# A change to a kernel

A Trainium2 kernel in raw Bass for eight cores. Each change is traced through the code before it is run; then its result is given, and at the end why.

## The kernel

This version passes the check below. Parts that the changes do not touch are left out, as marked.

~~~python
import os
from contextlib import ExitStack
import numpy as np
import ml_dtypes
import concourse.bass as bass
import concourse.mybir as mybir
from concourse.bass_utils import run_bass_kernel_spmd
F32 = mybir.dt.float32
BF16 = mybir.dt.bfloat16
F8 = mybir.dt.float8e4
AF = mybir.ActivationFunctionType
ALU = mybir.AluOpType
# ... lines 13 to 15 left out
D = 1024
FF = 4096
P = 128
# ... lines 19 to 38 left out
def _consts():
    bf = ml_dtypes.bfloat16
    blk = np.zeros((P, P), dtype=np.float32)
# ... lines 42 to 54 left out
    def wait_ge(self, sem, val):
        if val <= 0 or self.met.get(sem.name, 0) >= val:
            return
        self.met[sem.name] = val
        self.e.wait_ge(sem, val)
class Turns:
    def __init__(self):
        self.at = {}
        self.used = 0
    def fill(self, key):
        self.at[key] = len(self.at)
# ... lines 66 to 86 left out
    B, S, Dm = x.shape
# ... lines 88 to 106 left out
def emit_all(nc, stack):
    K = Ctx()
    S = Sems()
    K.S = S
    K.stack = stack
    K.nc = nc
    K.pe, K.ve, K.se = Eng(nc.tensor), Eng(nc.vector), Eng(nc.scalar)
    K.sp, K.gp = Eng(nc.sync), Eng(nc.gpsimd)
    K.T0, K.T1 = Turns(), Turns()
    K.x_in = nc.dram_tensor("x_in", [2, 2048, D], F32, kind="ExternalInput")
    K.x_out = nc.dram_tensor("x_out", [2, 2048, D], F32, kind="ExternalOutput")
    K.W = {k: nc.dram_tensor(k, dev_shape(k, s), F32, kind="ExternalInput")
# ... lines 119 to 123 left out
    K.s_xn0 = nc.dram_tensor("s_xn0", [NT, P, D], BF16)
    K.s_of = nc.dram_tensor("s_of", [NT, P, D], BF16)
    K.s_xn1 = nc.dram_tensor("s_xn1", [NT, P, D], BF16)
    K.s_q1 = nc.dram_tensor("s_q1", [NT, P, D], BF16)
    K.s_x1 = nc.dram_tensor("s_x1", [NT, P, D], F32)
    K.s_x2 = nc.dram_tensor("s_x2", [NT, P, D], F32)
    K.s_w1t = [nc.dram_tensor(f"s_w1t{i}", [32, P, D], F8) for i in (0, 1)]
    K.s_w2t = [nc.dram_tensor(f"s_w2t{i}", [32, P, D], F8) for i in (0, 1)]
    K.s_wT = {k: nc.dram_tensor("s_" + k + "T", [8, P, D], BF16) for k in ATTN1}
    K.ps = stack.enter_context(nc.psum_tensor("ps", [P, 4096], F32))
    def sb(name, shape, dt):
        return stack.enter_context(nc.sbuf_tensor(name, shape, dt))
    def sem(name):
        return stack.enter_context(nc.semaphore(name))
    K.ident = sb("ident", [P, P], BF16)
    K.mask = sb("mask", [P, P], BF16)
    K.blk = sb("blk", [P, P], BF16)
    K.ones = sb("ones", [P, P], F32)
    K.onesb = sb("onesb", [P, 64], BF16)
    K.epsc = sb("epsc", [P, 1], F32)
    K.nbg = sb("nbg", [P, 8], F32)
    K.b1c0 = sb("b1c0", [P, 32], F32)
    K.sums = sb("sums", [P, 64], F32)
    K.psum2 = sb("psum2", [P, 2], F32)
    K.ws = [sb(f"ws{i}", [P, 2], F32) for i in (0, 1)]
    K.th = sb("th", [P, 2], F32)
    K.thn = sb("thn", [P, 2], F32)
    K.s1all = sb("s1all", [P, NT], F32)
    S.c_ld = sem("c_ld")
    S.ph = sem("ph")
    S.t0, S.t0e = sem("t0_full"), sem("t0_free")
    S.t1, S.t1e = sem("t1_full"), sem("t1_free")
    S.wl = [sem(f"wn_ld{i}") for i in range(6)]
    S.stg = [sem(f"stage_st{i}") for i in range(4)]
    S.p_abs = sem("prep_abs")
    S.p_sum = sem("prep_sum")
    S.p_tern = sem("prep_tern")
    K.phase = 0
    K.wl_val = {}
    K.wl_cnt = [0] * 5
    K.stg_base = [0] * 4
# ... lines 165 to 175 left out
    K.n_c = 7 * 16
    S.c_rdy = sem("c_rdy")
# ... lines 178 to 193 left out
    S = K.S
# ... lines 195 to 201 left out
def bank(K, b, n=1):
    return K.ps[:, b * 512:(b + n) * 512]
def t16(K, b, dt):
    return K.ps[:, b * 512:(b + 1) * 512].bitcast(dt)
# ... lines 206 to 208 left out
        mm = K.nc.tensor.matmul(bank(K, b0 + i), K.ones[0:1, :], row[:, i * 512:(i + 1) * 512],
                                start=True, stop=True)
# ... lines 211 to 213 left out
def by_tile(ap, t):
    return ap.rearrange("p (t j c) -> p t j c", t=t, j=8)
def prep_buffers(K, sk, tag, nw):
    nc = K.nc
    K.nw = nw
    K.wn = [sk.enter_context(nc.sbuf_tensor(f"wn{tag}{i}", [P, D], F32)) for i in range(nw)]
    K.below = [sk.enter_context(nc.sbuf_tensor(f"below{tag}{i}", [P, D], BF16)) for i in (0, 1)]
    K.tern = [sk.enter_context(nc.sbuf_tensor(f"tern{tag}{i}", [P, D], F8)) for i in range(4)]
def prep_load_wn(K, L, n):
    gp, S = K.gp, K.S
# ... lines 224 to 231 left out
    K.wl_val[(L, n)] = (s, K.wl_cnt[s] + 16)
# ... lines 233 to 245 left out
    ve, S, v = K.ve, K.S, K.nc.vector
# ... lines 247 to 259 left out
    ve, S, v = K.ve, K.S, K.nc.vector
# ... lines 261 to 268 left out
def prep_store(K, L, m):
    gp, S = K.gp, K.S
# ... lines 271 to 274 left out
def phase1(K):
    S, nc = K.S, K.nc
    with ExitStack() as sk:
        def sb(name, shape, dt):
            return sk.enter_context(nc.sbuf_tensor(name, shape, dt))
        def sem(name):
            return K.stack.enter_context(nc.semaphore(name))
        K.wproj = [sb("w" + c, [P, 8 * D], BF16) for c in "gvkq"]
        K.xt = [sb(f"xt{i}", [P, 2 * D], F32) for i in (0, 1)]
        K.xtok = [sb(f"xtok{i}", [P, D], BF16) for i in (0, 1)]
        K.xnb = [sb(f"xnb{i}", [P, 2 * D], BF16) for i in (0, 1)]
        K.kfm = [sb(f"kfm{i}", [P, 2 * D], BF16) for i in (0, 1)]
        K.qfm = [sb(f"qfm{i}", [P, 2 * D], BF16) for i in (0, 1)]
        K.vtok = [sb(f"vtok{i}", [P, 2 * D], BF16) for i in (0, 1)]
        K.ktok = [sb(f"ktok{i}", [P, 2 * D], BF16) for i in (0, 1)]
        K.G2 = [sb(f"G2{i}", [P, 2 * D], BF16) for i in (0, 1)]
        K.F = sb("F", [P, 2 * D], BF16)
        K.vtfm = sb("vtfm", [P, 2 * D], BF16)
        K.spg = [sb(f"spg{i}", [P, 512], F32) for i in (0, 1)]
        K.cs = [sb(f"cs{i}", [P, 513], F32) for i in (0, 1)]
        K.sm = [sb(f"sm{i}", [P, 4], F32) for i in (0, 1)]
        K.Tb = [sb(f"Tb{i}", [P, 16], F32) for i in (0, 1)]
        K.ees = sb("ees", [P, 16], F32)
        K.EE = [sb(f"EE{i}", [P, 16], F32) for i in (0, 1)]
        K.At = [sb(f"At{i}", [P, D], BF16) for i in (0, 1)]
        K.Wst = sb("Wst", [P, D], BF16)
        K.WT = sb("WT", [P, D], BF16)
        K.of = [sb(f"of{i}", [P, D], BF16) for i in (0, 1)]
        K.bn = sb("bn", [P, 24], F32)
        K.mv = sb("mv", [P, 4], F32)
        K.rl = sb("rl", [P, 2], F32)
        K.rstd = sb("rstd", [P, 2], F32)
        K.nb = sb("nb", [P, 2], F32)
        prep_buffers(K, sk, "a", 3)
        S.x_ld = [sem(f"x_ld{i}") for i in (0, 1)]
        S.xn_st = [sem(f"xn_st{i}") for i in (0, 1)]
        S.of_st = [sem(f"of_st{i}") for i in (0, 1)]
        S.wp_ld = [sem(f"wp_ld{i}") for i in range(4)]
        S.p_grp, S.a_h, S.v_h = sem("proj_done"), sem("proj_act"), sem("proj_ve")
        S.a_sp, S.v_cc, S.a_f = sem("softplus"), sem("gate_cc"), sem("gate_f")
        S.v_ee, S.a_ee = sem("ee_sum"), sem("ee_exp")
        S.v_st, S.a_rs, S.v_nb, S.a_xn = (sem("ln_stats"), sem("ln_rstd"),
                                          sem("ln_nb"), sem("ln_xn"))
        S.p_s, S.v_s = sem("score_done"), sem("score_mask")
        S.p_o, S.v_o = sem("out_done"), sem("out_gate")
        S.p_p, S.v_w = sem("state_done"), sem("state_decay")
        K.pcnt = {}
# ... lines 322 to 327 left out
        K.pcnt[(NB, 0)] = n
# ... lines 329 to 333 left out
        K.stg_base = [256] * 4
# ... lines 335 to 346 left out
def p1_pe(K):
    pe, S, t = K.pe, K.S, K.nc.tensor
    for it in range(-1, NB + 1):
        for g in range(16):
            if 0 <= it < NB:
# ... lines 352 to 355 left out
                xb = by_tile(K.xnb[it % 2], 2)
# ... lines 357 to 367 left out
            if it + 1 < NB and g in (5, 7):
# ... lines 369 to 372 left out
                ps = t16(K, 6, BF16)
# ... lines 374 to 377 left out
            if 0 <= it < NB and g in (9, 10, 13, 14):
# ... lines 379 to 381 left out
                if g < 12:
                    pe.wait_ge(S.v_h, 4 * (it + 1))
                    src = K.vtfm
                else:
                    pe.wait_ge(S.a_h, 12 * it + 8)
                    src = K.kfm[it % 2]
                ps = t16(K, 7, BF16)
# ... lines 389 to 394 left out
def p1_pe_chunk(K, b, c, r):
    pe, S, t = K.pe, K.S, K.nc.tensor
    ck = 2 * b + c
    kf, qf = K.kfm[b % 2], K.qfm[b % 2]
    if r in (0, 2):
# ... lines 400 to 403 left out
        for jj in range(4):
            col = (4 * h + jj) * 256 + c * P
            for par in (0, 1):
                rows = slice(par * 64, par * 64 + 64)
# ... lines 408 to 411 left out
    if r in (2, 4):
# ... lines 413 to 420 left out
        at = K.At[oh % 2]
        for jj in range(4):
            j = 4 * h + jj
            outs = [bank(K, 4)[par * 64:par * 64 + 64, jj * P:(jj + 1) * P] for par in (0, 1)]
# ... lines 425 to 451 left out
    if r == 6 and not p1_last(b, c):
# ... lines 453 to 455 left out
        ps = t16(K, 6, BF16)
# ... lines 457 to 460 left out
    S, g = K.S, K.nc.gpsimd
# ... lines 462 to 473 left out
    se, S, a = K.se, K.S, K.nc.scalar
# ... lines 475 to 541 left out
def p1_ve(K):
    ve, S, v = K.ve, K.S, K.nc.vector
# ... lines 544 to 547 left out
    for it in range(-1, NB + 1):
        lb = it + 1
        for g in range(16):
# ... lines 551 to 576 left out
            if lb < NB and g in (5, 7):
# ... lines 578 to 581 left out
                v.tensor_copy(K.xnb[lb % 2][:, tl * D:(tl + 1) * D],
                              t16(K, 6, BF16)).then_inc(S.t0e, 1)
# ... lines 584 to 590 left out
def p1_ve_gate(K, it, g):
    ve, S, v = K.ve, K.S, K.nc.vector
# ... lines 593 to 599 left out
    v.scalar_tensor_tensor(
# ... lines 601 to 603 left out
        ALU.mult, ALU.add).then_inc(S.v_cc, 1)
# ... lines 605 to 610 left out
def p1_ve_chunk(K, b, c, r):
    ve, S, v = K.ve, K.S, K.nc.vector
    ck = 2 * b + c
    if r in (0, 2):
# ... lines 615 to 617 left out
        v.tensor_tensor(K.At[sh % 2].ap().rearrange("p (h t) -> p h t", h=8),
                        bank(K, 2, 2).rearrange("p (h t) -> p h t", h=8),
                        K.mask.ap().unsqueeze(1).broadcast_to([P, 8, P]),
                        ALU.mult).then_inc(S.v_s, 1)
    if r in (2, 4):
# ... lines 623 to 628 left out
        v.tensor_tensor(K.of[ck % 2][:, h * 512:(h + 1) * 512].rearrange("p (j t) -> p j t", j=4),
                        bank(K, 4).rearrange("p (j t) -> p j t", j=4),
                        g2[:, 4 * h:4 * h + 4, c * P:(c + 1) * P],
                        ALU.mult).then_inc(S.v_o, 1)
    if r in (4, 5) and not p1_last(b, c):
# ... lines 634 to 637 left out
        v.tensor_tensor(K.Wst[:, h * 512:(h + 1) * 512].rearrange("p (j t) -> p j t", j=4),
                        bank(K, 5).rearrange("p (j t) -> p j t", j=4),
                        ee[:, 8 * c + 4 * h:8 * c + 4 * h + 4].unsqueeze(2).broadcast_to([P, 4, P]),
                        ALU.mult).then_inc(S.v_w, 1)
    if r == 6 and not p1_last(b, c):
        k = K.T0.take(("wt", b, c))
        ve.wait_ge(S.t0, k + 1)
        v.tensor_tensor(K.WT.ap().rearrange("p (j t) -> p j t", j=8),
                        t16(K, 6, BF16).rearrange("p (j t) -> p j t", j=8),
                        K.blk.ap().unsqueeze(1).broadcast_to([P, 8, P]),
                        ALU.mult).then_inc(S.t0e, 1)
def p1_sp(K):
    sp, S, s = K.sp, K.S, K.nc.sync
    x = K.x_in.ap().rearrange("b (n t p) d -> (b n) p t d", t=2, p=P)
    for it in range(-1, NB + 1):
# ... lines 653 to 662 left out
        if it + 1 < NB:
            n = it + 1
            sp.wait_ge(S.t0e, K.T0.at[("x", n, 1)] + 1)
# ... lines 666 to 675 left out
def phase2(K):
    S, nc = K.S, K.nc
    with ExitStack() as sk:
        def sb(name, shape, dt):
            return sk.enter_context(nc.sbuf_tensor(name, shape, dt))
        def sem(name):
            return K.stack.enter_context(nc.semaphore(name))
# ... lines 683 to 726 left out
def p2_pe(K):
    pe, S, t = K.pe, K.S, K.nc.tensor
    for n in range(NF + 1):
        for ft in range(32):
            h = 32 * n + ft
            if n < NF:
# ... lines 733 to 735 left out
                xb = by_tile(K.xnB[n % 2], 4)
# ... lines 737 to 741 left out
            if n >= 1 and ft >= 8 and ft % 6 in (2, 3) and ft < 28:
                tl = 4 * (n - 1) + (ft - 8) // 6
                if ft % 6 == 2:
# ... lines 745 to 747 left out
                    ps = t16(K, 6, BF16)
# ... lines 749 to 752 left out
                else:
# ... lines 754 to 756 left out
                    ps = t16(K, 7, BF16)
# ... lines 758 to 765 left out
        for tt in range(4):
            u = 4 * n + tt
            b0 = 2 + 2 * (u % 2)
# ... lines 769 to 785 left out
def p2_gp(K):
    S, gp, g = K.S, K.gp, K.nc.gpsimd
    g.dma_start(K.wo.ap().rearrange("p (j e) -> p j e", j=8),
                K.W["L0_attn_Wo"].ap().rearrange("(j p) e -> p j e", p=P)).then_inc(S.wo_ld, 16)
    for i in range(64):
        prep_load_wn(K, 1, i)
        if i % 2 == 0:
            k = i // 2
            g.dma_start(K.s_wT[ATTN1[k // 8]].ap()[k % 8],
                        K.W[ATTN1[k // 8]].ap()[k % 8]).then_inc(S.wT_cv, 16)
# ... lines 796 to 801 left out
    for i in range(4):
        gp.wait_ge(S.stg[i], K.stg_base[i] + 16 * 16)
    gp.wait_ge(S.wT_cv, 16 * 32)
def p2_se(K):
    se, S, a = K.se, K.S, K.nc.scalar
    for n in range(NF + 1):
        for ft in range(32):
# ... lines 809 to 818 left out
            if n >= 1 and ft >= 5 and ft < 29:
                if ft % 6 == 5 and ft < 24:
                    tl = 4 * (n - 1) + ft // 6
                    se.wait_ge(S.v_xc, tl + 1)
                    if tl >= 1:
                        se.wait_ge(S.t1, K.T1.at[("x1", tl - 1)] + 1)
                    a.activation(K.xn1[:], K.xc[:], AF.Identity,
                                 scale=K.rs2[:, tl % 4:tl % 4 + 1]).then_inc(S.a_x1, 1)
                if ft % 6 == 4 and ft >= 10:
# ... lines 828 to 831 left out
                    a.activation(K.xst[tl % 2][:], t16(K, 7, BF16), AF.Copy).then_inc(S.t1e, 1)
# ... lines 833 to 835 left out
def p2_ve(K):
    ve, S, v = K.ve, K.S, K.nc.vector
    mv = K.mv2.ap().rearrange("p (t s) -> p t s", t=4)
    for n in range(NF + 1):
        for ft in range(32):
            if n >= 1 and ft == 3:
                ve.wait_ge(S.a_sd, n)
                v.reciprocal(K.rs2[:], K.std[:])
                v.drain()
            if n >= 1 and ft % 6 == 4 and ft < 24:
# ... lines 846 to 855 left out
                v.tensor_scalar(K.qm[:, 1:2], K.qm[:, 0:1], rs, 1e-5, ALU.mult, ALU.max)
                v.drain()
                v.reciprocal(K.qm[:, 2:3], K.qm[:, 1:2])
                v.tensor_scalar_mul(K.s1all[:, tl:tl + 1], K.qm[:, 1:2], 1.0 / 127.0)
                v.drain()
                v.tensor_scalar(K.qm[:, 3:4], K.qm[:, 2:3], rs, 127.0, ALU.mult, ALU.mult)
                v.drain()
                if tl >= 1:
                    ve.wait_ge(S.t0, K.T0.at[("q", tl - 1)] + 1)
                ve.wait_ge(S.x1_st[i], 16 * n)
                v.tensor_scalar(K.xr[i][:], K.xc[:], K.qm[:, 3:4], RND, ALU.mult, ALU.add)
# ... lines 867 to 869 left out
            if n >= 1 and ft >= 9 and ft % 6 == 3 and ft < 28:
# ... lines 871 to 874 left out
                v.tensor_copy(K.qst[tl % 2][:], t16(K, 6, BF16)).then_inc(S.t0e, 1)
            if n < NF and ft >= 28:
                tt = ft - 28
                ve.wait_ge(S.xr_ld[tt], 16 * (n + 1))
                v.tensor_tensor(K.xr[tt][:], K.xr[tt][:], K.b2bc[:], ALU.add)
# ... lines 880 to 883 left out
        for tt in range(4):
            u = 4 * n + tt
            ve.wait_ge(S.p_f2, u + 1)
            v.drain()
            v.tensor_tensor(K.xr[tt][:], K.xr[tt][:], bank(K, 2 + 2 * (u % 2), 2),
                            ALU.add).then_inc(S.v_acc, 1)
            v.drain()
            for q in (0, 1):
                v.bn_stats(K.bn2[:, tt * 12 + q * 6:tt * 12 + (q + 1) * 6],
                           K.xr[tt][:, q * 512:(q + 1) * 512])
            v.drain()
            v.bn_aggr(mv[:, tt, :], K.bn2[:, tt * 12:(tt + 1) * 12])
            if n >= 4 and tt < 3:
                for i in range(4 if tt == 2 else 6):
                    prep_tern(K, 1, 16 * (n - 4) + 6 * tt + i)
        v.drain().then_inc(S.v_mv, 1)
def p2_sp(K):
    sp, S, s = K.sp, K.S, K.nc.sync
    x = K.x_in.ap().rearrange("b (t p) d -> (b t) p d", p=P)
    def load_w(dst, src, q, done):
        s.dma_start(dst[:, q * 4 * D:(q + 1) * 4 * D].rearrange("p (t c) -> p t c", t=4),
                    src.ap()[4 * q:4 * q + 4].rearrange("t p c -> p t c")).then_inc(done[q], 16)
# ... lines 906 to 909 left out
    s.dma_start(K.b2row[:], K.W["L0_ffn_b2"].ap().rearrange("(o f) -> o f", o=1)).then_inc(S.b2_ld, 16)
# ... lines 911 to 913 left out
    for n in range(NF + 1):
        for ft in range(32):
# ... lines 916 to 924 left out
            if n < NF and ft in (6, 12, 18, 24):
                tt = ft // 6 - 1
                sp.wait_ge(S.v_q, 4 * (n - 1) + tt + 1)
                sp.wait_ge(S.x1_st[tt], 16 * n)
                s.dma_start(K.xr[tt][:], x[4 * n + tt]).then_inc(S.xr_ld[tt], 16)
            if n >= 1 and ft >= 10 and ft < 30 and ft % 6 in (4, 5):
                tl = 4 * (n - 1) + (ft - 10) // 6
                if ft % 6 == 4:
                    sp.wait_ge(S.t0e, K.T0.at[("q", tl)] + 1)
                    s.dma_start(K.s_q1.ap()[tl], K.qst[tl % 2][:]).then_inc(S.q_st[tl % 2], 16)
                else:
                    sp.wait_ge(S.t1e, K.T1.at[("x1", tl)] + 1)
                    s.dma_start(K.s_xn1.ap()[tl], K.xst[tl % 2][:]).then_inc(S.xs_st[tl % 2], 16)
        if n == NF:
            break
        for tt in range(4):
            u = 4 * n + tt
            sp.wait_ge(S.v_acc, u + 1)
            s.dma_start(K.s_x1.ap()[u], K.xr[tt][:]).then_inc(S.x1_st[tt], 16)
    for i in range(4):
        sp.wait_ge(S.x1_st[i], 16 * NF)
# ... lines 946 to 1001 stand in the diff
        def sb(name, shape, dt):
# ... lines 1003 to 1025 stand in the diff
        K.xh = [sb(f"xh{i}_", [P, 512], F32) for i in range(NXH)]
        K.nxs = sb("nxs", [P, 1], F32)
        K.xsr = sb("xsr", [1, 1], F32)
        K.xeps = sb("xeps", [P, 1], F32)
        S.wk_ld = [sem(f"wk_ld{i}") for i in (0, 1)]
# ... lines 1031 to 1037 stand in the diff
        S.v_od, S.v_pr, S.v_at = sem("o_copied"), sem("o_prod"), sem("attn_done")
        S.xh_ld = [sem(f"xh_ld{i}") for i in range(NXH)]
        S.x2_st = [sem(f"x2_st{i}") for i in range(NXH)]
        p3_plan(K)
        p3_pe(K)
# ... lines 1043 to 1051 stand in the diff
    t.matmul(bank(K, 5)[:, 0:1], K.ones[0:1, :], K.xsr[:], start=True,
             stop=True).then_inc(S.p_nx, 1)
    pe.wait_ge(S.v_nx, 1)
# ... lines 1055 to 1102 stand in the diff
    f = K.F[g]
    bk = 6 + f % 2
# ... lines 1105 to 1147 stand in the diff
    p3_se_norm(K, 0)
    for i in range(NS):
        se.wait_ge(S.p_qk, i + 1)
        if i >= NP:
            se.wait_ge(S.p_av, i - NP + 1)
        a.activation(K.Pr[i % NP][:], bank(K, 2 * (i % 2), 2), AF.Exp,
                     bias=-14.0, scale=0.125).then_inc(S.a_ex, 1)
        if i % 256 == 64 * 3 + 46 and i < 768:
            p3_se_norm(K, i // 256 + 1)
def p3_se_norm(K, half):
    se, S, a = K.se, K.S, K.nc.scalar
    se.wait_ge(S.v_ssq, 16 * (half + 1))
    a.activation(K.lsq[:], K.ssq[:], AF.Ln, bias=K.xeps[:])
    a.drain()
    se.wait_ge(S.v_ut, 8 * half)
    a.activation(K.rsv[:], K.lsq[:], AF.Exp, scale=-0.5).then_inc(S.a_rsv, 1)
# ... lines 1164 to 1169 stand in the diff
    for g in K.pro:
        p3_ve_take(K, g)
# ... lines 1172 to 1187 stand in the diff
    half, pp = divmod(u, 4)
# ... lines 1189 to 1198 stand in the diff
    u, qc = divmod(m, 4)
    ve.wait_ge(S.p_av, 16 * (m + 1))
# ... lines 1201 to 1208 stand in the diff
    f = K.F[g]
    ps = bank(K, 6 + f % 2)
    ve.wait_ge(S.p_f, f + 1)
    if kind in "KQ":
        ve.wait_ge(S.p_qk, 64 * (u - 1))
        dst = (K.kT if kind == "K" else K.qT)[u % 2]
        v.tensor_copy(dst[:, n * 512:(n + 1) * 512], ps).then_inc(S.v_fe, 1)
# ... lines 1216 to 1236 stand in the diff
                      t16(K, 6 + f % 2, BF16)).then_inc(S.v_fe, 1)
    elif kind == "W":
        k = 32 * u + n
        ve.wait_ge(S.xh_ld[k % NXH], 16 * (k // NXH + 1))
        v.tensor_tensor(K.xh[k % NXH][:], K.xh[k % NXH][:], ps, ALU.add).then_inc(S.v_fe, 1)
# ... lines 1242 to 1259 stand in the diff
    def load_wv(half):
        s.dma_start(K.wvT.ap().rearrange("p (i c) -> p i c", i=4),
                    K.s_wT["L1_attn_Wv"].ap()[4 * (half % 2):4 * (half % 2) + 4]
                    .rearrange("i p c -> p i c")).then_inc(S.wv_ld, 16)
    s.dma_start(K.xsr[:], K.W["L1_attn_xsa_scale"].ap().rearrange("(o f) -> o f", o=1)
                ).then_inc(S.nx_ld, 16)
    load_x(0)
    load_wv(0)
    for n in (1, 2, 3):
        load_x(n)
    load_kq(0)
    load_kq(1)
# ... lines 1272 to 1290 stand in the diff
        if kind == "W":
            p3_sp_half(K, 32 * u + n, True)
            if 32 * u + n + NXH < 64:
# ... lines 1294 to 1299 stand in the diff
    cols = slice(hf * 512, (hf + 1) * 512)
    if out:
        sp.wait_ge(S.v_fe, K.F[("W", k // 32, k % 32)] + 1)
        s.dma_start(K.s_x2.ap()[tl][:, cols], K.xh[k % NXH][:]).then_inc(S.x2_st[k % NXH], 16)
    else:
        sp.wait_ge(S.x2_st[k % NXH], 16 * (k // NXH))
        s.dma_start(K.xh[k % NXH][:], K.s_x1.ap()[tl][:, cols]).then_inc(S.xh_ld[k % NXH], 16)
def phase4(K):
    S, nc = K.S, K.nc
    with ExitStack() as sk:
        def sb(name, shape, dt):
            return sk.enter_context(nc.sbuf_tensor(name, shape, dt))
        def sem(name):
            return K.stack.enter_context(nc.semaphore(name))
        K.u1 = sb("u1", [P, 32 * D], F8)
        K.u2 = sb("u2", [P, 32 * D], F8)
        K.q1 = [sb(f"q1{i}", [P, D], BF16) for i in range(3)]
        K.x2 = [sb(f"x2{i}", [P, D], F32) for i in range(3)]
        K.h4 = [sb(f"h4{i}", [P, FF], BF16) for i in (0, 1)]
# ... lines 1319 to 1346 left out
def p4_pe(K):
    pe, S, t = K.pe, K.S, K.nc.tensor
    w1 = K.u1.ap().rearrange("p (i j r) -> p i j r", i=32, j=8)
    for it in range(NT + 1):
        for fc in range(8):
            n = 8 * it + fc
            if it < NT:
# ... lines 1354 to 1356 left out
                for j in range(8):
                    mm = t.matmul(bank(K, n % 2).rearrange("p (a b) -> p a b", a=4),
# ... lines 1359 to 1361 left out
            if it >= 1 and fc % 2 == 1:
# ... lines 1363 to 1365 left out
                if q % 2 == 0:
                    k = K.T0.fill(("h", it - 1, q))
                    pe.wait_ge(S.t0e, k)
                    ps = t16(K, 6, BF16)
                else:
                    k = K.T1.fill(("h", it - 1, q))
                    pe.wait_ge(S.t1e, k)
                    ps = t16(K, 7, BF16)
                for j in range(8):
                    mm = t.transpose(ps[:, j * P:(j + 1) * P],
                                     hh[:, (8 * q + j) * P:(8 * q + j + 1) * P], K.ident[:])
                mm.then_inc(S.t0 if q % 2 == 0 else S.t1, 1)
        if it >= 1:
            u = it - 1
            pe.wait_ge(S.v_o4, u - 1)
            b0 = 2 + 2 * (u % 2)
            for ft in range(32):
                q = ft // 8
                pe.wait_ge(S.t1e if q % 2 else S.t0e,
                           (K.T1 if q % 2 else K.T0).at[("h", u, q)] + 1)
                pe.wait_ge(S.w2_ld[ft // 4], 32)
                for hf in (0, 1):
                    mm = t.matmul(bank(K, b0 + hf), K.q2[:, ft * P:(ft + 1) * P],
                                  K.u2[:, ft * D + hf * 512:ft * D + (hf + 1) * 512],
                                  start=ft == 0, stop=ft == 31)
            mm.then_inc(S.p_o4, 1)
def p4_se(K):
    se, S, a = K.se, K.S, K.nc.scalar
    for it in range(NT + 1):
        for fc in range(8):
            n = 8 * it + fc
            if it < NT:
                se.wait_ge(S.v_z, n + 1)
                if it >= 2:
                    se.wait_ge(S.t0, K.T0.at[("h", it - 2, 2)] + 1)
                    se.wait_ge(S.t1, K.T1.at[("h", it - 2, 3)] + 1)
                a.activation(K.h4[it % 2][:, fc * 512:(fc + 1) * 512], K.z[n % 2][:],
                             AF.Gelu).then_inc(S.a_g4, 1)
            if it >= 1 and fc in (3, 7):
# ... lines 1405 to 1407 left out
                a.activation(K.q2[:, q * D:(q + 1) * D], t16(K, 7, BF16),
                             AF.Copy).then_inc(S.t1e, 1)
def p4_ve(K):
# ... lines 1411 to 1413 left out
    for it in range(NT + 1):
# ... lines 1415 to 1417 left out
        for fc in range(8):
            n = 8 * it + fc
            if it < NT:
                ve.wait_ge(S.p_g4, n + 1)
                ve.wait_ge(S.a_g4, n - 1)
                v.scalar_tensor_tensor(K.z[n % 2][:], bank(K, n % 2), K.s1w[:, it:it + 1],
                                       K.b1bc[:, fc * 512:(fc + 1) * 512],
                                       ALU.mult, ALU.add).then_inc(S.v_z, 1)
                if fc >= 1:
                    p4_ve_max(K, it, fc - 1)
            if it >= 1 and fc in (1, 5):
# ... lines 1429 to 1431 left out
                v.tensor_copy(K.q2[:, q * D:(q + 1) * D], t16(K, 6, BF16)).then_inc(S.t0e, 1)
        if it < NT:
# ... lines 1434 to 1444 left out
            for q in range(4):
                cols = slice(q * D, (q + 1) * D)
# ... lines 1447 to 1450 left out
        if it >= 1:
            u = it - 1
            ve.wait_ge(S.p_o4, u + 1)
            b0 = 2 + 2 * (u % 2)
            v.scalar_tensor_tensor(K.x2[u % 3][:], bank(K, b0, 2), K.s2[u % 2][:],
                                   K.x2[u % 3][:], ALU.mult, ALU.add).then_inc(S.v_o4, 1)
# ... lines 1457 to 1460 left out
def p4_sp(K):
    sp, S, s = K.sp, K.S, K.nc.sync
    xo = K.x_out.ap().rearrange("b (t p) d -> (b t) p d", p=P)
    def load_u(dst, src, q, done):
        s.dma_start(dst[:, q * 4 * D:(q + 1) * 4 * D].rearrange("p (t c) -> p t c", t=4),
                    src.ap()[4 * q:4 * q + 4].rearrange("t p c -> p t c")).then_inc(done[q], 16)
# ... lines 1467 to 1490 left out
~~~

## The check

Each version is built for the chip and then run in the instruction-level simulator with its race detector on. The run must end, and the outputs must be finite and agree with the reference within bounds. A version can fail by a data race, a semaphore race, a deadlock, NaN or inf, wrong values, a read of memory that it has not written, or a refusal by the build. The simulator fills memory that was never written with NaN and refuses most reads of bytes that still belong to an earlier tile.

## Change 1, to the kernel above

~~~diff
--- before.py
+++ after.py
@@ -946,56 +946,43 @@
     for i in (0, 1):
         sp.wait_ge(S.q_st[i], 16 * NT // 2)
         sp.wait_ge(S.xs_st[i], 16 * NT // 2)
-LAG = 2
-NP = 6
+NP = 7
 NU = 16
 NS = NU * 64
 NXH = 4
+NAT = 9
 def p3_plan(K):
-    K.wins = []
-    for m in range(64):
-        K.wins.append([])
+    K.slots = [[] for m in range(256)]
+    K.pro = [("V", 0, t) for t in range(16)] + [(c, 0, k) for k in range(4) for c in "KQ"]
+    K.tail = [("W", 1, t) for t in range(16, 24)] + [("D", 63, 0)]
+    K.tail += [("W", 1, t) for t in range(24, 32)]
     for u in range(NU):
-        b, p = divmod(u, 8)
-        g = [("U", u, 0), ("U", u, 1)]
-        if p in (2, 3, 6, 7) and u < 14:
-            half = (u + 2) // 4
-            g += [("V", half, 8 * (p % 2) + t) for t in range(8)]
+        p = u % 4
+        turns = [("U", u, 0), ("U", u, 1)]
+        values, outs, kq = [], [], []
+        if p >= 2 and u < 14:
+            values = [("V", (u + 2) // 4, 8 * (p - 2) + t) for t in range(8)]
         if u < 15:
-            g += [(c, u + 1, k) for k in range(4) for c in "KQ"]
+            kq = [(c, u + 1, k) for k in range(4) for c in "KQ"]
         if u in (8, 9):
-            g += [("W", 0, 16 * (u - 8) + t) for t in range(16)]
-        sizes = {2: (2, 0, 0, 0), 10: (3, 3, 3, 1), 18: (5, 5, 6, 2), 26: (7, 7, 7, 5)}[len(g)]
-        for c in range(4):
-            K.wins[4 * u + c], g = g[:sizes[c]], g[sizes[c]:]
-    K.wins[62] = [("W", 1, t) for t in range(8)]
-    K.wins[63] = [("W", 1, t) for t in range(8, 16)]
-    K.pro = [("V", 0, t) for t in range(16)] + [(c, 0, k) for k in range(4) for c in "KQ"]
-    K.F = {}
-    for g in K.pro:
-        K.F[g] = len(K.F)
-    for m in range(64):
-        if m >= 1:
-            K.F[("D", m - 1, 0)] = len(K.F)
-        for g in K.wins[m]:
-            K.F[g] = len(K.F)
-    K.F[("D", 63, 0)] = len(K.F)
-    K.tail = [("W", 1, t) for t in range(16, 32)]
-    for g in K.tail:
-        K.F[g] = len(K.F)
-def p3_pieces(K, i):
-    if i < 5:
-        return []
-    m, r = divmod(i - 5, 16)
-    if m > 63:
-        return []
-    if r == 0:
-        return [(("D", m - 1, 0), 0)] if m >= 1 else []
-    g = K.wins[m]
-    n = 8 * len(g)
-    span = 8 if m % 4 == 3 and len(g) <= 2 else 15
-    lo, hi = n * min(r - 1, span) // span, n * min(r, span) // span
-    return [(g[k // 8], k % 8) for k in range(lo, hi)]
+            outs = [("W", 0, 16 * (u - 8) + t) for t in range(16)]
+        if p == 3 or u == 9:
+            order = turns + values + outs + kq
+        else:
+            order = turns + kq + values + outs
+        pieces = [(g, j) for g in order for j in range(8)]
+        n = len(pieces)
+        for k in range(16):
+            K.slots[16 * u + k] += pieces[n * k // 16:n * (k + 1) // 16]
+    for k in range(8):
+        K.slots[248 + k] += [(("W", 1, 2 * k + t), j) for t in (0, 1) for j in range(8)]
+    for m in range(63):
+        K.slots[4 * m + 6].insert(0, (("D", m, 0), 7))
+    done = [g for g in K.pro]
+    for slot in K.slots:
+        done += [g for g, j in slot if j == 7]
+    done += K.tail
+    K.F = {g: f for f, g in enumerate(done)}
 def phase3(K):
     S, nc = K.S, K.nc
     with ExitStack() as sk:
@@ -1003,23 +990,22 @@
             return sk.enter_context(nc.sbuf_tensor(name, shape, dt))
         def sem(name):
             return K.stack.enter_context(nc.semaphore(name))
-        K.xk = [sb(f"xk{i}_", [P, 4 * D], BF16) for i in range(6)]
+        K.xk = [sb(f"xk{i}_", [P, 4 * D], BF16) for i in range(5)]
         K.wk = [sb(f"wk{i}_", [P, D], BF16) for i in (0, 1)]
         K.wq = [sb(f"wq{i}_", [P, D], BF16) for i in (0, 1)]
         K.wvT = sb("wvT", [P, 4 * D], BF16)
         K.woT = sb("woT", [P, 8 * D], BF16)
         K.kT = [sb(f"kT{i}_", [P, 2048], BF16) for i in (0, 1)]
         K.qT = [sb(f"qT{i}_", [P, 2048], BF16) for i in (0, 1)]
-        K.vk = sb("vk", [P, 6 * 2048], BF16)
+        K.vk = sb("vk", [P, 6 * 16 * 192], BF16)
         K.uT = [sb(f"uT{i}_", [P, 2048], BF16) for i in (0, 1)]
-        K.at = sb("at", [P, 10 * 2048], BF16)
+        K.at = sb("at", [P, NAT * 2048], BF16)
         K.Pr = [sb(f"Pr{i}_", [P, D], BF16) for i in range(NP)]
         K.utok = sb("utok", [P, 2048], BF16)
         K.OD = sb("OD", [P, D], F32)
         K.prod = sb("prod", [P, 512], BF16)
         K.tq = sb("tq", [P, 512], F32)
         K.Rc = sb("Rc", [P, 512], F32)
-        K.vsq = sb("vsq", [P, 512], F32)
         K.ssq = sb("ssq", [P, 128], F32)
         K.lsq = sb("lsq", [P, 128], F32)
         K.rsv = sb("rsv", [P, 128], F32)
@@ -1031,7 +1017,8 @@
         S.wq_ld = [sem(f"wq_ld{i}") for i in (0, 1)]
         S.wv_ld, S.wo1_ld = sem("wv_ld"), sem("wo1_ld")
         S.nx_ld, S.p_nx, S.v_nx = sem("nx_ld"), sem("nx_spread"), sem("nx_ready")
-        S.xk_ld = [sem(f"xk_ld{i}") for i in range(6)]
+        S.xk_ld = [sem(f"xk_ld{i}") for i in range(5)]
+        S.d_sh = sem("d_moved")
         S.p_f, S.v_fe = sem("fill_done"), sem("fill_taken")
         S.v_ssq, S.a_rsv, S.v_ut = sem("v_ssq"), sem("v_rsqrt"), sem("u_tok")
         S.p_qk, S.a_ex, S.p_av = sem("qk_done"), sem("exp_done"), sem("av_done")
@@ -1043,9 +1030,9 @@
         p3_se(K)
         p3_ve(K)
         p3_sp(K)
-def p3_vk(K, u, kt, par):
-    c = (u % 6) * 2048 + kt * P + par * 64
-    return K.vk[:, c:c + 64]
+        p3_gp(K)
+def p3_vk4(K):
+    return K.vk.ap().rearrange("p (s t g e) -> p s t g e", s=6, t=16, g=3)
 def p3_pe(K):
     pe, S, t = K.pe, K.S, K.nc.tensor
     pe.wait_ge(S.nx_ld, 16)
@@ -1055,48 +1042,72 @@
     for g in K.pro:
         for j in range(8):
             p3_pe_piece(K, g, j)
-    for i in range(NS + 6):
-        if i < NS:
-            u, qc, kt = i // 64, i // 16 % 4, i % 16
-            if i % 64 == 0:
-                pe.wait_ge(S.v_fe, K.F[("Q", u, 3)] + 1)
-            if i >= 2:
-                pe.wait_ge(S.a_ex, i - 1)
-            b0 = 2 * (i % 2)
-            for par in (0, 1):
-                rows = slice(par * 64, par * 64 + 64)
-                mm = t.matmul(bank(K, b0 + par), K.kT[u % 2][rows, kt * P:(kt + 1) * P],
-                              K.qT[u % 2][rows, qc * 512:(qc + 1) * 512], start=True, stop=True)
-            mm.then_inc(S.p_qk, 1)
-        if LAG <= i < NS + LAG:
-            p3_pe_av(K, i - LAG)
-        for g, j in p3_pieces(K, i):
-            p3_pe_piece(K, g, j)
-    p3_pe_piece(K, ("D", 63, 0), 0)
-    for g in K.tail:
+    for i in range(NS):
+        u, qc, kt = i // 64, i // 16 % 4, i % 16
+        if i % 64 == 0:
+            pe.wait_ge(S.v_fe, K.F[("Q", u, 3)] + 1)
+        if i >= 2:
+            pe.wait_ge(S.a_ex, i - 1)
+        b0 = 2 * (i % 2)
+        for par in (0, 1):
+            rows = slice(par * 64, par * 64 + 64)
+            mm = t.matmul(bank(K, b0 + par), K.kT[u % 2][rows, kt * P:(kt + 1) * P],
+                          K.qT[u % 2][rows, qc * 512:(qc + 1) * 512], start=True, stop=True)
+        mm.then_inc(S.p_qk, 1)
+        c, r = divmod(i, 4)
+        if r == 0:
+            for g, j in K.slots[c]:
+                p3_pe_piece(K, g, j)
+        elif c >= 1:
+            p3_pe_av(K, 4 * c - 4, r)
+    p3_pe_av(K, NS - 4, 1)
+    for g in K.tail[0:1]:
         for j in range(8):
             p3_pe_piece(K, g, j)
-def p3_pe_av(K, i):
-    pe, S, t = K.pe, K.S, K.nc.tensor
-    u, kt = i // 64, i % 16
-    if kt == 0:
-        pe.wait_ge(S.v_od, i // 16)
-        pe.wait_ge(S.v_fe, K.F[("V", u // 4, 15)] + 1)
-    pe.wait_ge(S.a_ex, i + 1)
-    pr = K.Pr[i % NP]
-    for par in (0, 1):
-        t.matmul(bank(K, 4)[par * 64:par * 64 + 64, :], p3_vk(K, u, kt, par),
-                 pr[:, par * 512:(par + 1) * 512],
-                 start=kt == 0, stop=kt == 15, skip_group_check=True)
-    for par in (0, 1):
-        mm = t.matmul(bank(K, 5)[par * 64:par * 64 + 64, :], K.onesb[:],
-                      pr[:, par * 512:(par + 1) * 512],
-                      start=kt == 0, stop=kt == 15, skip_group_check=True)
-    mm.then_inc(S.p_av, 1)
+    p3_pe_av(K, NS - 4, 2)
+    for g in K.tail[1:2]:
+        for j in range(8):
+            p3_pe_piece(K, g, j)
+    p3_pe_av(K, NS - 4, 3)
+    for g in K.tail[2:]:
+        for j in range(8) if g[0] != "D" else (7,):
+            p3_pe_piece(K, g, j)
+def p3_pe_av(K, a, r):
+    pe, S = K.pe, K.S
+    if r == 1:
+        if a % 16 == 0:
+            pe.wait_ge(S.v_od, a // 16)
+            pe.wait_ge(S.v_fe, K.F[("V", a // 256, 15)] + 1)
+        pe.wait_ge(S.a_ex, a + 2)
+        p3_pe_near(K, a)
+        p3_pe_near(K, a + 1)
+    elif r == 2:
+        pe.wait_ge(S.a_ex, a + 4)
+        p3_pe_cross(K, a).then_inc(S.p_av, 1)
+        p3_pe_cross(K, a + 1).then_inc(S.p_av, 1)
+        p3_pe_cross(K, a + 2)
+        p3_pe_cross(K, a + 3)
+    else:
+        p3_pe_near(K, a + 2).then_inc(S.p_av, 1)
+        p3_pe_near(K, a + 3).then_inc(S.p_av, 1)
+def p3_pe_near(K, i):
+    t, pr = K.nc.tensor, K.Pr[i % NP]
+    c = (i // 64 % 6 * 16 + i % 16) * 192
+    t.matmul(bank(K, 4), K.vk[0:64, c:c + 128], pr[0:64, 0:512],
+             start=i % 16 == 0, stop=False, skip_group_check=True)
+    return t.matmul(bank(K, 5), K.vk[64:P, c + 64:c + 192], pr[64:P, 512:D],
+                    start=i % 16 == 0, stop=i % 16 == 15, skip_group_check=True)
+def p3_pe_cross(K, i):
+    t, pr = K.nc.tensor, K.Pr[i % NP]
+    c = (i // 64 % 6 * 16 + i % 16) * 192
+    t.matmul(bank(K, 5), K.vk[0:64, c + 64:c + 192], pr[0:64, 512:D],
+             start=False, stop=False, skip_group_check=True)
+    return t.matmul(bank(K, 4), K.vk[64:P, c:c + 128], pr[64:P, 0:512],
+                    start=False, stop=False, skip_group_check=True)
 def p3_xk(K, b, tile):
     n = 4 * b + tile // 4
-    K.pe.wait_ge(K.S.xk_ld[n % 6], 16 * (n // 6 + 1))
-    return by_tile(K.xk[n % 6], 4)
+    K.pe.wait_ge(K.S.xk_ld[n % 5], 16 * (n // 5 + 1))
+    return by_tile(K.xk[n % 5], 4)
 def p3_pe_piece(K, g, j):
     pe, S, t = K.pe, K.S, K.nc.tensor
     kind, u, n = g
@@ -1105,43 +1116,36 @@
     if j == 0:
         pe.wait_ge(S.v_fe, f - 1)
     o = bank(K, bk)
-    last = j == 7
-    for par in (0, 1):
-        hs = slice(par * 64, par * 64 + 64)
-        if kind in "KQ":
-            xb = p3_xk(K, u // 8, 4 * n)
-            pe.wait_ge((S.wk_ld if kind == "K" else S.wq_ld)[u % 2], 16 * (u // 2 + 1))
-            w = (K.wk if kind == "K" else K.wq)[u % 2]
-            mm = t.matmul(o[hs].rearrange("p (a b) -> p a b", a=4),
-                          w[:, j * P + par * 64:j * P + par * 64 + 64], xb[:, :, j, :],
-                          start=j == 0, stop=j == 7, skip_group_check=True)
-        elif kind == "V":
-            xb = p3_xk(K, u // 2, n)
-            pe.wait_ge(S.wv_ld, 16 * (u + 1))
-            wv = K.wvT.ap().rearrange("p (i j r) -> p i j r", i=4, j=8)
-            mm = t.matmul(o[hs].rearrange("p (a b) -> p a b", a=4),
-                          xb[:, n % 4, j, hs], wv[:, :, j, :],
-                          start=j == 0, stop=j == 7, skip_group_check=True)
-        elif kind == "U":
-            pe.wait_ge(S.v_ut, 2 * u + n + 1)
-            c = (8 * n + j) * P
-            mm = t.transpose(t16(K, bk, BF16)[hs, j * P:(j + 1) * P],
-                             K.utok[:, c + par * 64:c + par * 64 + 64], K.ident[:])
-        elif kind == "W":
-            tt, hf = n // 2, n % 2
-            pe.wait_ge(S.wo1_ld, 16)
-            pe.wait_ge(S.v_at, 32 if u == 0 else 61 + n // 8)
-            w = K.woT.ap().rearrange("p (i j r) -> p i j r", i=8, j=8)
-            c = ((8 * u + j) % 10) * 2048 + tt * P + par * 64
-            mm = t.matmul(o[hs].rearrange("p (a b) -> p a b", a=4),
-                          K.at[:, c:c + 64], w[:, 4 * hf:4 * hf + 4, j, :],
-                          start=j == 0, stop=j == 7, skip_group_check=True)
-        else:
-            pe.wait_ge(S.v_pr, u + 1)
-            last = True
-            mm = t.matmul(o[hs], K.blk[:, hs], K.prod[:], start=True, stop=True,
-                          skip_group_check=True)
-    if last:
+    if kind in "KQ":
+        xb = p3_xk(K, u // 8, 4 * n)
+        pe.wait_ge((S.wk_ld if kind == "K" else S.wq_ld)[u % 2], 16 * (u // 2 + 1))
+        w = (K.wk if kind == "K" else K.wq)[u % 2]
+        mm = t.matmul(o.rearrange("p (a b) -> p a b", a=4), w[:, j * P:(j + 1) * P],
+                      xb[:, :, j, :], start=j == 0, stop=j == 7, skip_group_check=True)
+    elif kind == "V":
+        xb = p3_xk(K, u // 2, n)
+        pe.wait_ge(S.wv_ld, 16 * (u + 1))
+        wv = K.wvT.ap().rearrange("p (i j r) -> p i j r", i=4, j=8)
+        mm = t.matmul(o.rearrange("p (a b) -> p a b", a=4), xb[:, n % 4, j, :],
+                      wv[:, :, j, :], start=j == 0, stop=j == 7, skip_group_check=True)
+    elif kind == "U":
+        pe.wait_ge(S.v_ut, 2 * u + n + 1)
+        c = (8 * n + j) * P
+        mm = t.transpose(t16(K, bk, BF16)[:, j * P:(j + 1) * P], K.utok[:, c:c + P], K.ident[:])
+    elif kind == "W":
+        tt, hf = n // 2, n % 2
+        pe.wait_ge(S.wo1_ld, 16)
+        pe.wait_ge(S.v_at, 32 if u == 0 else 61 + n // 8)
+        w = K.woT.ap().rearrange("p (i j r) -> p i j r", i=8, j=8)
+        c = ((8 * u + j) % NAT) * 2048 + tt * P
+        mm = t.matmul(o.rearrange("p (a b) -> p a b", a=4), K.at[:, c:c + P],
+                      w[:, 4 * hf:4 * hf + 4, j, :], start=j == 0, stop=j == 7,
+                      skip_group_check=True)
+    else:
+        pe.wait_ge(S.v_pr, u + 1)
+        pe.wait_ge(S.v_fe, f - 1)
+        mm = t.matmul(o, K.blk[:], K.prod[:], start=True, stop=True, skip_group_check=True)
+    if j == 7:
         mm.then_inc(S.p_f, 1)
 def p3_se(K):
     se, S, a = K.se, K.S, K.nc.scalar
@@ -1164,6 +1168,7 @@
 def p3_ve(K):
     ve, S, v = K.ve, K.S, K.nc.vector
     v.memset(K.xeps[:], XSA_EPS)
+    v.memset(K.vk.ap().rearrange("p (k g e) -> p k g e", g=3, e=64)[:, :, 1, :], 1.0)
     ve.wait_ge(S.p_nx, 1)
     v.tensor_scalar_mul(K.nxs[:], bank(K, 5)[:, 0:1], -1.0)
     v.drain().then_inc(S.v_nx, 1)
@@ -1172,16 +1177,24 @@
         if g == ("V", 0, 15):
             for hf in (0, 1):
                 p3_ve_utok(K, 0, hf)
-    for i in range(NS + 6):
-        if i % 16 == 1 and 17 <= i < NS + 2:
-            p3_ve_end(K, (i - 17) // 16)
-        for g, j in p3_pieces(K, i):
-            if j == 7 or g[0] == "D":
-                p3_ve_take(K, g)
+    for i in range(NS):
+        if i % 4 == 0:
+            for g, j in K.slots[i // 4]:
+                if j == 7:
+                    p3_ve_take(K, g)
+        if i % 16 == 3 and i >= 19:
+            p3_ve_end(K, i // 16 - 1)
+        if i % 16 == 5 and i >= 19:
+            p3_ve_recip(K, i // 16 - 1)
         if i % 64 in (58, 61) and i // 64 < 15:
             p3_ve_utok(K, i // 64 + 1, (i % 64 - 58) // 3)
-    p3_ve_take(K, ("D", 63, 0))
-    for g in K.tail:
+    for g in K.tail[0:2]:
+        p3_ve_take(K, g)
+    p3_ve_end(K, 63)
+    for g in K.tail[2:6]:
+        p3_ve_take(K, g)
+    p3_ve_recip(K, 63)
+    for g in K.tail[6:]:
         p3_ve_take(K, g)
 def p3_ve_utok(K, u, hf):
     ve, S, v = K.ve, K.S, K.nc.vector
@@ -1189,10 +1202,9 @@
     ve.wait_ge(S.a_rsv, half + 1)
     if u >= 1:
         ve.wait_ge(S.p_f, K.F[("U", u - 1, hf)] + 1)
-    c = (u % 6) * 2048 + hf * D
     r = K.rsv.ap().rearrange("p (t h) -> p t h", t=16)[:, 8 * hf:8 * hf + 8, 2 * pp:2 * pp + 2]
     v.tensor_tensor(K.utok[:, hf * D:(hf + 1) * D].rearrange("p (t h e) -> p t h e", t=8, h=2),
-                    K.vk[:, c:c + D].rearrange("p (t h e) -> p t h e", t=8, h=2),
+                    p3_vk4(K)[:, u % 6, 8 * hf:8 * hf + 8, 0:3:2, :],
                     r.unsqueeze(3).broadcast_to([P, 8, 2, 64]), ALU.mult).then_inc(S.v_ut, 1)
 def p3_ve_end(K, m):
     ve, S, v = K.ve, K.S, K.nc.vector
@@ -1201,8 +1213,13 @@
     v.drain()
     v.tensor_copy(K.OD[:], bank(K, 4, 2)).then_inc(S.v_od, 1)
     v.drain()
-    v.tensor_tensor(K.prod[:], K.OD[:, 0:512], K.uT[u % 2][:, qc * 512:(qc + 1) * 512],
+    cols = slice(qc * 512, (qc + 1) * 512)
+    v.tensor_tensor(K.prod[0:64, :], K.OD[0:64, 0:512], K.uT[u % 2][0:64, cols], ALU.mult)
+    v.tensor_tensor(K.prod[64:P, :], K.OD[64:P, 512:D], K.uT[u % 2][64:P, cols],
                     ALU.mult).then_inc(S.v_pr, 1)
+def p3_ve_recip(K, m):
+    K.ve.wait_ge(K.S.d_sh, 32 * (m + 1))
+    K.nc.vector.reciprocal(K.Rc[:], K.Rc[:])
 def p3_ve_take(K, g):
     ve, S, v = K.ve, K.S, K.nc.vector
     kind, u, n = g
@@ -1216,21 +1233,21 @@
     elif kind == "V":
         ve.wait_ge(S.p_av, 64 * (4 * u - 2))
         s0 = 4 * u % 6
-        vk = K.vk.ap().rearrange("p (s k) -> p s k", s=6)[:, :, n * P:(n + 1) * P]
-        src = ps.rearrange("p (s k) -> p s k", s=4)
+        vk = p3_vk4(K)[:, :, n, 0:3:2, :]
+        src = ps.rearrange("p (s h e) -> p s h e", s=4, h=2)
         k = min(4, 6 - s0)
         if k < 4:
             v.tensor_copy(vk[:, 0:4 - k], src[:, k:4])
         v.tensor_copy(vk[:, s0:s0 + k], src[:, 0:k])
         v.drain().then_inc(S.v_fe, 1)
-        sq = K.vsq.ap().rearrange("p (s k) -> p s k", s=4)
+        sq = K.tq.ap().rearrange("p (s h e) -> p s h e", s=4, h=2)
         if k < 4:
             v.tensor_tensor(sq[:, k:4], vk[:, 0:4 - k], vk[:, 0:4 - k], ALU.mult)
         v.tensor_tensor(sq[:, 0:k], vk[:, s0:s0 + k], vk[:, s0:s0 + k], ALU.mult)
         v.drain()
         if u >= 1:
             ve.wait_ge(S.a_rsv, u)
-        v.tensor_reduce(K.ssq[:, 8 * n:8 * n + 8], K.vsq.ap().rearrange("p (h e) -> p h e", h=8),
+        v.tensor_reduce(K.ssq[:, 8 * n:8 * n + 8], K.tq.ap().rearrange("p (h e) -> p h e", h=8),
                         axis=AX.X, op=ALU.add).then_inc(S.v_ssq, 1)
     elif kind == "U":
         v.tensor_copy(K.uT[u % 2][:, n * D:(n + 1) * D],
@@ -1242,18 +1259,18 @@
     else:
         ut = K.uT[u // 4 % 2][:, (u % 4) * 512:(u % 4 + 1) * 512]
         v.scalar_tensor_tensor(K.tq[:], ps, K.nxs[:], ut, ALU.mult, ALU.mult).then_inc(S.v_fe, 1)
-        v.reciprocal(K.Rc[:], K.OD[:, 512:D])
         v.drain()
-        v.tensor_tensor(K.tq[:], K.tq[:], K.OD[:, 0:512], ALU.add)
+        v.tensor_tensor(K.tq[0:64, :], K.tq[0:64, :], K.OD[0:64, 0:512], ALU.add)
+        v.tensor_tensor(K.tq[64:P, :], K.tq[64:P, :], K.OD[64:P, 512:D], ALU.add)
         v.drain()
-        c = (u // 4 % 10) * 2048 + (u % 4) * 512
+        c = (u // 4 % NAT) * 2048 + (u % 4) * 512
         v.tensor_tensor(K.at[:, c:c + 512], K.tq[:], K.Rc[:], ALU.mult).then_inc(S.v_at, 1)
 def p3_sp(K):
     sp, S, s = K.sp, K.S, K.nc.sync
     def load_x(n):
-        s.dma_start(K.xk[n % 6].ap().rearrange("p (t c) -> p t c", t=4),
+        s.dma_start(K.xk[n % 5].ap().rearrange("p (t c) -> p t c", t=4),
                     K.s_xn1.ap()[4 * n:4 * n + 4].rearrange("t p c -> p t c")
-                    ).then_inc(S.xk_ld[n % 6], 16)
+                    ).then_inc(S.xk_ld[n % 5], 16)
     def load_kq(u):
         s.dma_start(K.wk[u % 2][:], K.s_wT["L1_attn_Wk"].ap()[u % 8]).then_inc(S.wk_ld[u % 2], 16)
         s.dma_start(K.wq[u % 2][:], K.s_wT["L1_attn_Wq"].ap()[u % 8]).then_inc(S.wq_ld[u % 2], 16)
@@ -1272,19 +1289,18 @@
     s.dma_start(K.woT.ap().rearrange("p (i c) -> p i c", i=8),
                 K.s_wT["L1_attn_Wo"].ap().rearrange("i p c -> p i c")).then_inc(S.wo1_ld, 16)
     load_x(4)
-    load_x(5)
     for k in range(NXH):
         p3_sp_half(K, k, False)
     sp.wait_ge(S.p_f, K.F[("V", 0, 15)] + 1)
     load_wv(1)
-    for g in K.pro[-1:] + [g for w in K.wins for g in w] + K.tail:
+    for g in K.pro[-1:] + [g for c in K.slots for g, j in c if j == 7] + K.tail:
         kind, u, n = g
         if kind == "Q" and n == 3 and u + 2 < NU:
             sp.wait_ge(S.p_f, K.F[g] + 1)
             load_kq(u + 2)
-        if kind == "Q" and u == 7 and n < 2:
+        if kind == "Q" and u == 7 and n < 3:
             sp.wait_ge(S.p_f, K.F[g] + 1)
-            load_x(6 + n)
+            load_x(5 + n)
         if kind == "V" and n == 15 and u < 3:
             sp.wait_ge(S.p_f, K.F[g] + 1)
             load_wv(u + 1)
@@ -1294,6 +1310,13 @@
                 p3_sp_half(K, 32 * u + n + NXH, False)
     for i in range(NXH):
         sp.wait_ge(S.x2_st[i], 16 * (64 // NXH))
+def p3_gp(K):
+    gp, S, g = K.gp, K.S, K.nc.gpsimd
+    for m in range(64):
+        gp.wait_ge(S.v_od, m + 1)
+        gp.wait_ge(S.v_at, m)
+        g.dma_start(K.Rc[0:64, :], K.OD[64:P, 0:512]).then_inc(S.d_sh, 16)
+        g.dma_start(K.Rc[64:P, :], K.OD[0:64, 512:D]).then_inc(S.d_sh, 16)
 def p3_sp_half(K, k, out):
     sp, S, s = K.sp, K.S, K.nc.sync
     tl, hf = k // 2, k % 2
~~~

### Trace

1. Hunks in order.
- Plan: `LAG` goes, `NP` 6→7, `NAT = 9`; `K.wins` and `p3_pieces` become `K.slots[0..255]`. `K.F` is numbered by the slot where piece j==7 stands.
- Buffers: `xk` 6→5, `vk` 6*2048→6*16*192 (value, ones, value), `at` 10→9, `vsq` removed, semaphore `d_sh` added.
- `p3_pe`: groups of four score steps; attention as near/cross matmuls of K=64 rows, M=128, into banks 4 and 5.
- `p3_pe_piece`: the two 64-column halves merge into one 128-column matmul.
- `p3_ve`: ones memset, `p3_ve_recip`, split products, `tq` in place of `vsq`.
- `p3_sp`: five-slot x loads. `p3_gp`: DMAs move the denominators from `OD` to `Rc`.

2. Space. Per partition: xk −8192, vk 24576→36864 = +12288, at −4096, Pr +2048, vsq −2048. Sum 0 bytes, so no growth.

3. Arithmetic of the attention. `near` puts rows 0:64 with vk columns c..c+128 (value of head 0, ones) into bank 4: partitions 0-63 numerator, 64-127 denominator of head 0. `cross` adds rows 64:128 with the same columns and `pr[64:P, 0:512]` to bank 4. Bank 5 takes columns c+64..c+192 (ones, value of head 1): partitions 0-63 denominator, 64-127 numerator. The DMAs take `OD[64:P, 0:512]` to `Rc[0:64]` and `OD[0:64, 512:D]` to `Rc[64:P]`. Sides match.

4. Start and stop flags. Order per group a: r=1 near(a), near(a+1); r=2 cross(a..a+3); r=3 near(a+2), near(a+3). For a%16==0 near(a) sets start on banks 4 and 5, each written on all 128 partitions, so every quadrant is cleared first. Last group a%16=12: near(a+3) is the final write and has bank 5 `stop` at i%16==15. Bank 4 has `stop=False` always. Does the missing stop matter? The skill's PSUM page says last_mm has no observable effect on hardware, so the bytes are complete; whether the simulator demands a closed group is not shown, and `skip_group_check=True` is passed on each.

5. Row tiles in one bank. Bank 4 receives a matmul from row tile 0 (rows 0:64) and then bank 5 one from row tile 64. Does a bank see two row tiles concurrently? near(a): bank 4 rows 0, bank 5 rows 64. near(a+1): bank 4 rows 0, bank 5 rows 64. Then cross(a): bank 5 from rows 0:64, directly after near(a+1) wrote bank 5 from rows 64:128. The PSUM page says TensorE writes from different row tiles into one bank × quadrant must not be concurrent and can raise a collision. The sequence at r=1→r=2 is separated by one score step (rows 0:64 to b0, rows 64:128 to b0+1). Those score matmuls stand between: near(a+1)-bank5 from rows 64, score par 0 from rows 0, score par 1 from rows 64, cross bank 5 from rows 0. Row tile 64's queue has score par 1 after near's bank 5; row tile 0 only needs par 0 finished before cross begins. near(a+1)'s bank 4 and bank 5 start almost together, then par 0 and par 1 start together, then cross bank 5 after par 0. So bank 5's near is done when cross starts, given equal 512 columns. Within r=2, cross(a) alternates bank 5 (rows 0) and bank 4 (rows 64): no mixed tiles. At r=2→r=3 the score pair again separates. At r=3→r=1 the r=0 score pair and slots separate, then r=1's score pair. The order of same-tile work therefore keeps different tiles off one bank. In the tail, `p3_pe_av(K, NS - 4, 1)` → tail W → cross: a full-K matmul group separates them. The ordering looks designed for this rule.

6. `p_av` counts. Each group increments twice at r=2 and twice at r=3. The r=2 increment follows cross(a), cross(a+1); step a's Pr needs near(a) and cross(a), both earlier. MATMULs complete in program order, so count a+1 covers Pr(a). r=3's near(a+2) and near(a+3) close theirs. Count at end of group: a+4. `se.wait_ge(S.p_av, i - NP + 1)` with NP=7.

7. Deadlock on Pr? Score i needs a_ex ≥ i−1; exp i needs p_av ≥ i−6. Group c with a=4c−4: r=1 at i=4c+1 waits a_ex ≥ a+2=4c−2, fine. r=2 at i=4c+2 waits a_ex ≥ 4c. Exp 4c−1 needs p_av ≥ 4c−7... that is p_av ≥ (4c−1)−6 = 4c−7, and the previous group finished with p_av = 4c−4. Closes. Score 4c+3 waits a_ex ≥ 4c+2, so exp 4c+1 needs p_av ≥ 4c−5; held. Score 4c+4 needs a_ex ≥ 4c+3, exp 4c+2 needs 4c−4; held. Score 4c+5 needs exp 4c+3, p_av ≥ 4c−3: after r=2 it is 4c−2, and r=3 gives 4c. Closes.

8. End of a block m. Last group a=16m+12 runs at i=16m+17..19. VE calls `p3_ve_end` at i%16==3, m=i//16−1, i.e. i=16m+19, waiting p_av 16(m+1). PE block m+1 starts at i=16m+21 with v_od ≥ m+1. VE order before `end`: slots at i=16m+16 (slot 4m+4). PE emits slot 4m+4 at i=16m+16, earlier than that. Then VE `recip` at i=16m+21, after slot 4m+5 (taken at VE i=16m+20, PE i=16m+20). PE there needs nothing from block m+1. The recip waits d_sh ≥ 32(m+1), produced by GP after v_od m+1 and v_at m. v_at m comes from D of m−1, taken in slot 4(m−1)+6=4m+2, earlier on VE. Closes.

9. D of m: slot 4m+6, first entry, taken at VE i=16m+24, after recip. PE waits `v_pr ≥ u+1` from `p3_ve_end`, done. Its j is 7 only, and `pe.wait_ge(S.v_fe, f - 1)` was added inside the else branch. But D is inserted at the front of a slot whose preceding slot may end in the middle of an F group: slots split pieces at n*k//16. If group X has pieces 0..3 in slot 4m+5 and 4..7 in slot 4m+6, D is executed between. `done` then puts D before X: F[D]=f, F[X]=f+1. X's j=0 used bk = 6+F[X]%2, the other bank from D's. X's earlier wait was v_fe ≥ F[X]−1 = f: takes 0..f−1, which covers the last user f−1 of X's bank. Started before D, that is satisfiable: takes up to f−1 precede. D needs v_fe ≥ f−1, i.e. take f−2, the last on its bank. Banks alternate properly.

10. Does VE's X take wait correctly? p_f ≥ F+1; D completes first. Good. p_f increments follow F order.

11. U placement. `turns` lead unit u at slot 16u; U needs v_ut ≥ 2u+n+1, from utok(u) at VE i=64(u−1)+58 and 61, before. utok(u+1) at i%64==58 waits p_f of U(u,hf), earlier, and a_rsv ≥ half+1. p=3 orders turns, values, kq: V for half h+1 ends in u=4h+3. utok(4h+4) at i=64(4h+3)+58 needs a_rsv h+2, which SE emits after exp i=256h+238 (=64·3+46), waiting v_ssq 16(h+2). V pieces in u=3: n = 2+8+8 = 18 groups, 144 pieces, 9 per slot; V ends at piece 80, slot index 8, i=64u+32. Before 46, closes. For u=3 block m=4u uses uT[u]: `p3_ve_end(4u)` at i=64u+19 needs U(u,0) columns 0:1024, taken by VE. U0 finishes at piece 8, slot 0 (9 pieces); U1 at piece 16, slot 1. For units with 10 groups, 80 pieces, 5 per slot: U0 ends slot 1, U1 ends slot 3 (i=64u+12). Unit 15: 16 pieces, one per slot: U0 ends at slot 16u+7, VE i=64u+28, but `end(4u)` runs at 64u+19 and reads uT columns 0:512.

12. Is this a fault? Slot u=15: `turns` only, since u<15 fails for kq. n=16, slot k holds pieces k..k+1, so U(15,0) j=7 stands in slot 247, VE i=988; `p3_ve_end(K, 60)` is at i=979. uT[15%2] then still holds unit 13's u. Product for block 60 uses stale values. Correction to step 9, which assumed only one D falls inside a group: unit 15 has one piece per slot, so U(15,0) covers slots 240 to 247. The D inserts there are `K.slots[4 * m + 6]`: m=59 at slot 242 and m=60 at slot 246, both before j==7 of U(15,0) in slot 247. With b the number of the last group finished in slot 239 or earlier, `done` gives F[D59]=b+1, F[D60]=b+2, F[U(15,0)]=b+3.

14. Run it. At i=960 PE takes slot 240: piece j==0 of U(15,0) executes `pe.wait_ge(S.v_fe, f - 1)` = b+2, so the takes numbered 0 to b+1 are needed, D59's among them. D59 increments `p_f` only from PE slot 242, which stands behind this wait. VE takes D59 only after `ve.wait_ge(S.p_f, f + 1)`. PE waits on VE, VE waits on PE. Can another `v_fe` increment substitute? Each take gives one, and VE takes in `slots` order, so v_fe stops at b+1. The cycle is closed. U(15,1) is worse: j==0 in slot 248, with W(1,0..13), D61 and D62 numbered before it.

15. Other units: 10-group units give five pieces a slot, so a group spans at most three slots while D's stand four apart; one D at most, and step 9 holds there.

16. Remaining places. x slots: `load_x(5)` follows Q(7,0), which unit 6 orders ahead of V(2,4), so that closes. `at` slot 0 is rewritten by D36 (slot 150) on tiles 0-3, read by W(0) in unit 8. `Rc` and `OD` are guarded by `v_at` and by recip's `d_sh`. `prod` is written by two VE operations with one increment on the second, on a strict FIFO queue; this is less weighty than the cycle.

17. Weighing. The stale `uT` of step 12 would give wrong values, but `end(60)` lies beyond i=960, where TensorE stops. The cycle in step 14 involves no timing and is met on every schedule. The forecast is a hang in unit 15 of phase 3.

Verdict before the run: it deadlocks (chance of passing: 4 in 100).

### Result

The version failed with a data race.

~~~text
PsumBankConflict: PSUM bank conflict (core 0): PE WRITE(ps) and the earlier PE WRITE(ps) both use PSUM bank 5, partitions 0-31, and nothing orders them: the earlier instruction is PE instruction #12415 and engine PE is only synchronized with PE instructions through #12404. PSUM collision: two Tensor Engine matmuls from different row tiles (stationary operands at SBUF partitions 64 and 0, tiling mode 64x128) write the same PSUM bank quadrant (partitions 0-127 and 0-127) without ordering. The PE array runs different row tiles of one tiling mode concurrently; on trn2 this is NRT error 1004 (PSUM_COLLISION) at 4 or more fp32 columns per matmul and silently wrong sums at 1-2 columns.
Prior Instruction I-19960 :  PE Matmult out=[dt.float32@ps_set+2560:[[4096, 128], [1, 512]]] in=[dt.bfloat16@Pr1__set+66048:[[1024, 64], [1, 512]], dt.bfloat16@vk_set+1179904:[[18432, 64], [1, 128]]] start_tensor_calc=False stop_tensor_calc=False tile_size=(64, 128) tile_position=(64, 0) 
Current Instruction I-19964 :  PE Matmult out=[dt.float32@ps_set+2560:[[4096, 128], [1, 512]]] in=[dt.bfloat16@Pr0__set+512:[[1024, 64], [1, 512]], dt.bfloat16@vk_set+64:[[18432, 64], [1, 128]]] start_tensor_calc=False stop_tensor_calc=False tile_size=(64, 128) tile_position=(0, 0) 
~~~

## Why change 1 failed

Another version passed the same check. Against the failing version (the hunks that bear on the fault; one other is left out):

~~~diff
--- before.py
+++ after.py
@@ -971,9 +971,9 @@
         else:
             order = turns + kq + values + outs
         pieces = [(g, j) for g in order for j in range(8)]
-        n = len(pieces)
+        size = len(pieces) if u < 15 else 128
         for k in range(16):
-            K.slots[16 * u + k] += pieces[n * k // 16:n * (k + 1) // 16]
+            K.slots[16 * u + k] += pieces[size * k // 16:size * (k + 1) // 16]
     for k in range(8):
         K.slots[248 + k] += [(("W", 1, 2 * k + t), j) for t in (0, 1) for j in range(8)]
     for m in range(63):
@@ -1018,7 +1018,7 @@
         S.wv_ld, S.wo1_ld = sem("wv_ld"), sem("wo1_ld")
         S.nx_ld, S.p_nx, S.v_nx = sem("nx_ld"), sem("nx_spread"), sem("nx_ready")
         S.xk_ld = [sem(f"xk_ld{i}") for i in range(5)]
-        S.d_sh = sem("d_moved")
+        S.d_sh, S.p_tl = sem("d_moved"), sem("tiles_swapped")
         S.p_f, S.v_fe = sem("fill_done"), sem("fill_taken")
         S.v_ssq, S.a_rsv, S.v_ut = sem("v_ssq"), sem("v_rsqrt"), sem("u_tok")
         S.p_qk, S.a_ex, S.p_av = sem("qk_done"), sem("exp_done"), sem("av_done")
@@ -1080,14 +1080,16 @@
             pe.wait_ge(S.v_fe, K.F[("V", a // 256, 15)] + 1)
         pe.wait_ge(S.a_ex, a + 2)
         p3_pe_near(K, a)
-        p3_pe_near(K, a + 1)
+        p3_pe_near(K, a + 1).then_inc(S.p_tl, 1)
     elif r == 2:
         pe.wait_ge(S.a_ex, a + 4)
+        pe.wait_ge(S.p_tl, a // 2 + 1)
         p3_pe_cross(K, a).then_inc(S.p_av, 1)
         p3_pe_cross(K, a + 1).then_inc(S.p_av, 1)
         p3_pe_cross(K, a + 2)
-        p3_pe_cross(K, a + 3)
+        p3_pe_cross(K, a + 3).then_inc(S.p_tl, 1)
     else:
+        pe.wait_ge(S.p_tl, a // 2 + 2)
         p3_pe_near(K, a + 2).then_inc(S.p_av, 1)
         p3_pe_near(K, a + 3).then_inc(S.p_av, 1)
 def p3_pe_near(K, i):
~~~

The cause is the switch in `p3_pe_av` from near to cross matmuls with no ordering between them. The operand offsets identify the pair. `vk_set+1179904` is 64·18432 + 256 and `Pr1` starts at row 64, so the prior is `p3_pe_near(K, a + 1)` with a=0, writing bank 5 from row tile 64. `Pr0__set+512` with `vk_set+64` is the first matmul of `p3_pe_cross(K, a)`, writing bank 5 from row tile 0.

Here the latest tie of TensorE to its own past runs through ScalarE's exponentials. The score matmuls at i=6 wait `a_ex` for 5, which proves score step 4 finished: likely #12404. Then come five slot pieces, two score matmuls and four near matmuls, ending at #12415. Cross's own `a_ex` wait for 4 proves no more.

The deciding rule, in the message and in the Trainium skill's PSUM page, is that different row tiles may not write one bank at once, and software must order them.

The third hunk puts a `p_tl` increment on the last matmul of each side and a wait before the next, using the semaphore added in the second. For a=0 the waits are 1 and 2; for a=4, 3 and 4. That is a cure by completion order. A real overlap on the chip raises error 1004 or gives wrong sums, but whether these two overlap across the two intervening score matmuls is not settled.

The trace in hindsight. Step 5 found the exact pair and the rule, then dismissed it: "So bank 5's near is done when cross starts, given equal 512 columns." That is a timing estimate, not an order. No semaphore that cross waits for follows the near matmul: `pe.wait_ge(S.a_ex, a + 4)` counts exponentials, which depend on scores and, from step `NP` on, on `p_av` counts that earlier groups have already given. Asking which increment made at or after `p3_pe_near(K, a + 1)` the cross matmul waits for would have shown it: none. The same step excused r=2→r=3, where `p3_pe_cross(K, a + 3)` ends in bank 4 from rows 64 and `p3_pe_near(K, a + 2)` begins there from rows 0, equally unordered.

Step 17 then ranked the unit 15 cycle first, though the race comes at i=6 and the cycle at i=960. The cycle of steps 13 and 14 holds on recount, as does step 12's stale `uT`; neither was run to. The passing version has neither: `size` is 128 for unit 15, so U(15,0) and U(15,1) end in slots 240 and 241, before D59 and before `p3_ve_end(K, 60)`.

To carry over. When a change splits matmuls into 64-row tiles that accumulate in a shared bank, find at each switch of row tile in that bank a wait before the new one that proves the last matmul of the old tile complete, or an explicit drain. Matmuls in between and equal column counts are not such an order.
